# A change to a kernel

A Trainium2 kernel in raw Bass. Each change is traced through the code before it is run; then its result is given, and at the end why.

## The inputs

From the reference program:

~~~python
kernel_name = 'mk_vit_tower_d2_tok_img768_r4_1c9512'
~~~

The reference program's inputs, by name, type and shape:

~~~text
x: float32 [16, 3, 96, 96]
L0_tok_W_proj: float32 [192, 768]
L0_tok_b_proj: float32 [192]
L0_attn_gamma: float32 [192]
L0_attn_beta: float32 [192]
L0_attn_w_qkv: float32 [192, 2304]
L0_attn_w_out: float32 [768, 192]
L0_attn_b_out: float32 [192]
L0_ffn_w_in: float32 [1024, 192]
L0_ffn_g_in: float32 [192]
L0_ffn_w_out: float32 [192, 512]
L0_ffn_g_out: float32 [512]
L1_attn_qkv_weight: float32 [576, 192]
L1_attn_q_bias: float32 [192]
L1_attn_v_bias: float32 [192]
L1_attn_proj_weight: float32 [192, 192]
L1_attn_proj_bias: float32 [192]
L1_attn_ttt_lr_weight: float32 [12, 1, 192]
L1_attn_ttt_lr_bias: float32 [12, 1]
L1_attn_ttt_norm_weight: float32 [12, 16]
L1_attn_ttt_norm_bias: float32 [12, 16]
L1_attn_W1: float32 [12, 16, 16]
L1_attn_b1: float32 [12, 1, 16]
L1_ffn_gate_w: float32 [8, 192]
L1_ffn_w13: float32 [8, 1024, 192]
L1_ffn_w2: float32 [8, 192, 512]
L1_ffn_norm_w: float32 [8, 192]
~~~

## The kernel

This version passes the check below. Parts that the changes do not touch are left out, as marked.

~~~python
import math
from contextlib import ExitStack
import numpy as np
import concourse.bass as bass
from concourse import mybir
F32, BF16, F16, U32 = mybir.dt.float32, mybir.dt.bfloat16, mybir.dt.float16, mybir.dt.uint32
ALU, ACT, AX = mybir.AluOpType, mybir.ActivationFunctionType, mybir.AxisListType
B, NP, D = 16, 36, 192
T = B * NP
CPP = 768
KC = CPP // 128
NT = -(-T // 128)
HF = D // 2
# ... lines 14 to 17 left out
TH, TD = 12, 16
G3 = 3
TT = -(-B // G3)
TR = G3 * NP
E, CAP = 8, int(math.ceil(1.25 * 2 * T / 8))
SH = CAP // 2
PARTS = ((0, 0), (0, 1), (1, 0))
# ... lines 25 to 31 left out
NROW = _at
def rows_of(i):
    return min(128, T - 128 * i)
def tower(nc, d, out):
    ctx = ExitStack()
    with ctx:
        def sb(name, shape, dt=F32):
            return ctx.enter_context(nc.sbuf_tensor(name, shape, dt))
        def sem(name):
            return ctx.enter_context(nc.semaphore(name))
        bank = [ctx.enter_context(nc.psum_tensor(f"bank{i}", [128, 512], F32)) for i in range(8)]
        v_scr = nc.dram_tensor("v_scratch", (T, AH * 2 * AD), F16).ap()
        V_W, K_W, WQKV_W = B * HP * 128, HP * B * 72, 2 * 3 * AH * AD
        arenaV = sb("arena_v", [128, V_W])
        arenaK = sb("arena_k", [128, K_W + WQKV_W])
# ... lines 47 to 61 left out
        arena = sb("arena_2", [128, A2W])
        def carve(at, *dims, rows=128, dt=F32):
            n = int(np.prod(dims))
            w = n if dt == F32 else (n + 1) // 2
            assert at[0] + w <= A2W, (at, w)
            v = arena[0:rows, at[0]:at[0] + w]
            at[0] += w
            if dt != F32:
                v = v.bitcast(dt)
            if len(dims) == 2:
                v = v.rearrange("p (a b) -> p a b", a=dims[0])
            if len(dims) == 3:
                v = v.rearrange("p (a b c) -> p a b c", a=dims[0], b=dims[1])
            if len(dims) == 4:
                v = v.rearrange("p (a b c e) -> p a b c e", a=dims[0], b=dims[1], c=dims[2])
            return v
        at = [0]
# ... lines 79 to 87 left out
        at = [KC * T]
# ... lines 89 to 94 left out
        xiT = carve(at, 2, T, rows=HF, dt=BF16)
        at = [0]
# ... lines 97 to 121 stand in the diff
            v = arenaK[0:rows, o_w7:o_w7 + 2 * n].bitcast(F16).rearrange("p (x j n) -> p x j n", x=2, j=2)
# ... lines 123 to 130 stand in the diff
        oh = carve(at, 2, NT, CAP, dt=F16)
        ohT = carve(at, 2, 2, T, rows=SH, dt=F16)
# ... lines 133 to 150 left out
        xnT = sb("xnT", [HF, 2, TT * TR])
        xnp = xnT[:, :, :].rearrange("p j n -> p (j n)").bitcast(F16).rearrange("p (x j n) -> p x j n", x=2, j=2)
        rows = sb("rows", [128, NROW])
        def row(name, r=128):
# ... lines 155 to 161 stand in the diff
        iota = sb("iota", [128, CAP], F16)
# ... lines 163 to 169 stand in the diff
        woraw = stage_a[:, 0:HP * D].rearrange("p (k n) -> p k n", k=HP)
        wiq, w2q = sb("wiq", [HF, 2, 2 * FH], BF16), sb("w2q", [128, 4, D], BF16)
        wa = sb("wa", [HF, 2, 2 * D])
# ... lines 173 to 175 left out
        bdw1 = sb("bdw1", [HF + 1, 2, HF])
        wpj = sb("wpj", [HF, 2, D])
        gateT = sb("gateT", [HF, 2, E])
        st, mv = sb("st", [128, NT, 6]), sb("mv", [128, NT, 2])
        arg, rs, half_ = sb("arg", [128, 2 * NT]), sb("rs", [128, 2 * NT]), sb("mhalf", [128, 2 * NT])
# ... lines 181 to 185 left out
        hv = [arenaV[0:TR, tail + TT * TH * n:tail + TT * TH * (n + 1)] for n in range(6)]
# ... lines 187 to 197 left out
        dve_s, act_s, pool_s = sem("dve_step"), sem("act_step"), sem("pool_step")
        ln_arg, ln_pow, ln_x = sem("ln_arg"), sem("ln_pow"), sem("ln_x")
        ld = {}
        def loaded(name):
            if name not in ld:
                ld[name] = sem(f"loaded_{name}")
            return ld[name]
        zeroed, idb_made = sem("zeroed"), sem("identity_bf16")
        v_stored, vbd_loaded = sem("v_stored"), [sem(f"v_of_pair{p}_loaded") for p in range(PAIRS)]
        exped, rinved, normed, hbias = sem("exped"), sem("rinved"), sem("normed"), sem("hbias")
        x_round, q_ready, yg_done, sq_done, arg2, pow2, y_round, yi_done = (sem(n) for n in (
            "xi_rounded", "xi_quantised", "y_times_g", "ysq_done", "y_arg", "y_pow", "y_rounded", "yi_quantised"))
        wq_part, wq_sum, wq_done = sem("weight_sums"), sem("weights_rounded"), sem("weights_quantised")
        bdw1_done = sem("bdw1_done")
        ehi_loaded = [sem(f"expert{e}_hi_loaded") for e in range(E)]
        elo_loaded = [sem(f"expert{e}_lo_loaded") for e in range(E)]
        negated = sem("expert_hi_negated")
        x_hi, x_lo, wv_hi, wv_lo, wqk_hi, wqk_lo, wo_hi, wo_lo = (sem(n) for n in (
# ... lines 216 to 228 stand in the diff
            "onehot", "onehotT", "z_split", "act_hi", "act_lo", "y_split", "moe_combined"))
        fin, stored = sem("output_ready"), sem("output_stored")
        use, count = {}, [0] * 8
        ring = [0, list(range(8))]
        def plan(*key, at=None):
            if at is None:
                at = ring[1][ring[0] % len(ring[1])]
                ring[0] += 1
            use[key] = (at, count[at])
            count[at] += 1
# ... lines 239 to 274 left out
        for i in range(NT):
            plan("x1T", i)
        for n in range(2):
# ... lines 278 to 296 stand in the diff
        for i in range(NT):
            plan("x2T", i)
# ... lines 299 to 315 left out
        def claim(eng, *key):
            b, n = use[key]
            if n:
                eng.wait_ge(free[b], n)
            return bank[b]
        def wait_full(eng, *key):
            b, n = use[key]
            eng.wait_ge(full[b], n + 1)
            return bank[b]
        def wait_evac(eng, *key):
            b, n = use[key]
            eng.wait_ge(free[b], n + 1)
        def fills(ins, *key):
            ins.then_inc(full[use[key][0]], 1)
        def frees(ins, *key):
            ins.then_inc(free[use[key][0]], 1)
        class Steps:
            def __init__(self, eng, s):
                self.eng, self.s, self.n = eng, s, 0
            def do(self, ins):
                ins.then_inc(self.s, 1)
                self.n += 1
            def settle(self):
                if self.n:
                    self.eng.wait_ge(self.s, self.n)
            def then(self, ins):
                self.do(ins)
                self.settle()
# ... lines 344 to 350 left out
        def negate_high(act, e):
            act.wait_ge(ehi_loaded[e], 32)
            nc.scalar.activation(w13p[e][:, 1], w13p[e][:, 0], ACT.Copy, scale=-1.0).then_inc(negated, 1)
            nc.scalar.activation(w2p[e][:, 1], w2p[e][:, 0], ACT.Copy, scale=-1.0).then_inc(negated, 1)
        def expert_low(pool, e):
            pool.wait_ge(negated, 2 * e + 2)
            nc.gpsimd.dma_start(w13p[e][:, 1], d["w13"][:, e], accum_op=ALU.add).then_inc(elo_loaded[e], 16)
            nc.gpsimd.dma_start(w2p[e][:, 1], d["w2"][:, e], accum_op=ALU.add).then_inc(elo_loaded[e], 16)
# ... lines 359 to 400 left out
        def _(pe):
            mm, tr = nc.tensor.matmul, nc.tensor.transpose
# ... lines 403 to 521 left out
            pe.wait_ge(bdw1_done, 1)
            pe.wait_ge(loaded("wkn"), 16)
# ... lines 524 to 528 left out
            for i in range(NT):
# ... lines 530 to 537 left out
                bk = claim(pe, "down", i)
                for m in range(4):
# ... lines 540 to 550 stand in the diff
                        for m, (a_, w_) in enumerate(PARTS):
                            for j in range(2):
# ... lines 553 to 558 stand in the diff
                    for m, (a_, w_) in enumerate(PARTS):
                        for j in range(2):
# ... lines 561 to 629 stand in the diff
                wait_evac(pe, "x2T", i)
# ... lines 631 to 635 left out
            pe.wait_ge(loaded("gateT"), 16)
# ... lines 637 to 644 left out
            pe.wait_ge(loaded("tri"), 16)
# ... lines 646 to 697 left out
            def down(e):
# ... lines 699 to 732 left out
        def _(dve):
# ... lines 734 to 815 left out
            def ttt_weights():
                for name in ("w1s", "bd", "wvT", "wa", "bmask"):
                    dve.wait_ge(loaded(name), 16)
# ... lines 819 to 826 left out
                        st_.do(ins)
# ... lines 828 to 834 stand in the diff
                st_.do(v.tensor_scalar(b1m[:], b1m[:], 1.0 / TD, None, ALU.mult))
# ... lines 836 to 842 left out
                v.tensor_copy(bdw1[HF:HF + 1, :, :].rearrange("p j n -> p (j n)"), b1c[HF:HF + 1, :]).then_inc(bdw1_done, 1)
# ... lines 844 to 915 left out
            for s in range(NT + 4):
# ... lines 917 to 935 left out
                if 0 <= s - 1 < NT:
# ... lines 937 to 940 left out
                    st_.do(v.tensor_reduce(am2[0:r, i:i + 1], sg[0:r, i % 4, :], AX.X, ALU.max, apply_absolute_value=True))
                if s == 3:
# ... lines 943 to 949 stand in the diff
                    bk = wait_full(dve, "down", i)
                    frees(v.scalar_tensor_tensor(out=h[0:r, i, :], in0=bk[0:r, 0:D], scalar=c2[0:r, i:i + 1], in1=h[0:r, i, :],
                                                 op0=ALU.mult, op1=ALU.add), "down", i)
                    wait_evac(dve, "down", i)
# ... lines 954 to 957 left out
            for i in range(NT):
                r = rows_of(i)
                bk = wait_full(dve, "x1T", i)
                dve.wait_ge(x1_hi, i + 1)
                frees(v.tensor_tensor(xnp[:, 1, :, 128 * i:128 * i + r], bk[0:HF, 0:256].rearrange("p (j n) -> p j n", j=2)[:, :, 0:r],
                                      xnp[:, 0, :, 128 * i:128 * i + r], ALU.subtract), "x1T", i)
            NH3 = 3 * TH
            def heads(ap, n):
                return ap[:, n * NH3:(n + 1) * NH3]
            def flat(x, n):
# ... lines 968 to 1027 stand in the diff
                                         z.rearrange("p t (h c) -> p t h c", c=TD),
                                         r_.rearrange("p (t h) -> p t h", h=TH).unsqueeze(3).broadcast_to([TR, 3, TH, TD]), ALU.mult))
# ... lines 1030 to 1039 left out
                dve.wait_ge(tt_sig, n + 1)
                st_.do(v.scalar_tensor_tensor(out=heads(hv[5], n), in0=r_, scalar=-1.0 / (TD * NP),
                                              in1=sig[:, 3 * n:3 * n + 3, :].rearrange("p t h -> p (t h)"), op0=ALU.mult, op1=ALU.mult))
                st_.then(v.tensor_tensor(sq, xh, bc(heads(hv[4], n)), ALU.mult))
# ... lines 1044 to 1097 stand in the diff
                bk = wait_full(dve, "proj", i)
                frees(v.tensor_tensor(h[0:r, i, :], bk[0:r, 0:D], h[0:r, i, :], ALU.add), "proj", i)
# ... lines 1100 to 1104 left out
            for i in range(NT):
                r = rows_of(i)
# ... lines 1107 to 1113 stand in the diff
            wait_evac(dve, "logits")
# ... lines 1115 to 1119 left out
            v.tensor_tensor(wts[:, :, 0], top[:, :, 1], top[:, :, 0], ALU.subtract).then_inc(lam, 1)
            st_.settle()
            st_.then(v.tensor_copy(topf[:], topi[:]))
            dve.wait_ge(loaded("iota8"), 16)
# ... lines 1124 to 1227 left out
        def _(act):
            st_ = Steps(act, act_s)
            a = nc.scalar.activation
            def table(function):
                act.wait_ge(pool_s, 1)
                st_.then(a(warm[:, :], half_[:, 0:1], function, scale=-1.0))
# ... lines 1234 to 1242 left out
            for i in range(NT):
                r = rows_of(i)
                bk = wait_full(act, "xnT", i)
                for j in range(2):
                    ins = a(xnT[:, j, 128 * i:128 * i + r], bk[0:HF, 128 * j:128 * j + r], ACT.Identity,
                            scale=cols[:, j:j + 1], bias=cols[:, 2 + j:3 + j])
# ... lines 1249 to 1276 left out
            for s in range(PAIRS + 3):
# ... lines 1278 to 1287 left out
                if 0 <= p < PAIRS:
# ... lines 1289 to 1291 left out
                    a(P16[:, p % 2, 0, :], P[:, p % 3, :], ACT.Copy).then_inc(p_hi, 1)
                p = s - 3
                if 0 <= p < PAIRS:
                    bk = wait_full(act, "PV", p)
                    a(aoT[:, 0, :, 72 * p:72 * p + 72], bk[:, 0:432].rearrange("p (h q) -> p h q", h=HP),
                      ACT.Copy).then_inc(ao_hi, 1)
                if s == 4:
                    act.wait_ge(loaded("woT"), 16)
# ... lines 1300 to 1309 stand in the diff
                    act.wait_ge(x_round, i + 1)
                    a(xi[0:r, i, :], xc[0:r, i, :], ACT.Identity, bias=nmagic[0:r, 0:1]).then_inc(q_ready, 1)
# ... lines 1312 to 1317 left out
            for s in range(NT + 3):
# ... lines 1319 to 1324 left out
                if 0 <= s - 1 < NT:
# ... lines 1326 to 1329 left out
                    a(junk[0:r, :], y[0:r, i % 3, :], ACT.Square, accum_out=ssq[0:r, i:i + 1]).then_inc(sq_done, 1)
                if 0 <= s - 3:
                    i, r = s - 3, rows_of(s - 3)
                    bk = wait_full(act, "yiT", i)
                    if i >= 2:
                        wait_full(act, "down", i - 2)
                    frees(a(yiT[:, i % 2, :, 0:r], bk[:, :].bitcast(BF16)[:, 0:512].rearrange("p (m n) -> p m n", m=4)[:, :, 0:r],
                            ACT.Copy), "yiT", i)
                if 0 <= s - 2 < NT:
                    i, r = s - 2, rows_of(s - 2)
                    act.wait_ge(y_round, i + 1)
# ... lines 1341 to 1349 stand in the diff
                    a(wb16[:, 0], wb[:, :, :], ACT.Copy).then_inc(tw_hi, 1)
            for i in range(NT):
                r = rows_of(i)
# ... lines 1353 to 1435 stand in the diff
                if i == 0:
# ... lines 1437 to 1439 left out
            for i in range(NT):
                r = rows_of(i)
                act.wait_ge(xs_f, i + 1)
                a(xsp[0:r, 0, i, :], xs[0:r, i, :], ACT.Copy).then_inc(xs_hi, 1)
# ... lines 1444 to 1475 left out
        def _(pool):
# ... lines 1477 to 1491 left out
            def weight_low(n, w, w16):
                pool.wait_ge(tw_hi, n + 1)
                g.tensor_tensor(w16[:, 1], w[:, :, :], w16[:, 0], ALU.subtract).then_inc(tw_lo, 1)
# ... lines 1495 to 1503 left out
            g.memset(arenaV[0:72, :], 0.0).then_inc(zeroed, 1)
            pool.wait_ge(ln_x, NT)
            pool.wait_ge(loaded("rows"), 16)
# ... lines 1507 to 1512 left out
            for p in range(PAIRS):
                pool.wait_ge(rinved, p + 1)
                pv = P[:, p % 3, :].rearrange("p (h k) -> p h k", k=NP)
                g.tensor_tensor(pv, pv, ri[:, p % 2, :].unsqueeze(2).broadcast_to([128, AH, NP]), ALU.mult).then_inc(normed, 1)
                if p == 4:
                    pool.wait_ge(wo_hi, 1)
                    g.tensor_tensor(woT[:, 1], woraw, woT[:, 0], ALU.subtract).then_inc(wo_lo, 1)
            expert_high(pool, 0)
# ... lines 1521 to 1527 stand in the diff
                if s < NT:
                    i, r = s, rows_of(s)
                    wait_evac(pool, "up", i)
                    g.tensor_tensor(sg[0:r, i % 4, :], y[0:r, i % 3, :], row("g_out", r), ALU.mult).then_inc(yg_done, 1)
# ... lines 1532 to 1571 stand in the diff
                ins = g.tensor_tensor(h[0:r, i, :], h[0:r, i, :], row("pb", r), ALU.add)
# ... lines 1573 to 1578 stand in the diff
                pool.wait_ge(ln_arg, 3 * NT + i + 1)
                both = [x[0:r, :].rearrange("p (x n) -> p x n", x=2)[:, :, i] for x in (rs, arg, half_)]
                g.tensor_tensor(both[0], both[1], both[2], ALU.pow).then_inc(ln_pow, 1)
                if i == 1:
                    wait_full(pool, "proj", NT - 1)
                    st_.then(g.memset(lg[:], 0.0))
                    g.memset(posf[:], 0.0).then_inc(zeroed, 1)
# ... lines 1586 to 1590 left out
def laid_out(x):
# ... lines 1592 to 1595 left out
    rows = [x["L1_attn_v_bias"], x["L0_tok_b_proj"], x["L1_attn_ttt_lr_bias"].reshape(-1), x["L0_attn_b_out"], x["L0_ffn_g_in"],
# ... lines 1597 to 1601 left out
    return {
# ... lines 1603 to 1611 left out
        "wa": tiles(qkv[0:2 * D].T, HF),
# ... lines 1613 to 1616 left out
        "wpj": tiles(x["L1_attn_proj_weight"].T, HF),
# ... lines 1618 to 1623 left out
        "tri": np.triu(np.ones((128, 128)), 1).astype(np.float16),
        "iota": c(np.broadcast_to(np.arange(CAP), (128, CAP)).astype(np.float16)),
# ... lines 1626 to 1632 stand in the diff
    import concourse.bacc as _bacc
    from concourse.bass_utils import run_bass_kernel_spmd as _run
# ... lines 1635 to 1643 left out
~~~

## The check

Each version is built for the chip and then run in the instruction-level simulator with its race detector on. The run must end, and the outputs must be finite and agree with the reference within bounds. A version can fail by a data race, a semaphore race, a deadlock, NaN or inf, wrong values, a read of memory that it has not written, or a refusal by the build. The simulator fills memory that was never written with NaN and refuses most reads of bytes that still belong to an earlier tile.

## Change 1, to the kernel above

~~~diff
--- before.py
+++ after.py
@@ -97,25 +97,13 @@
         CZ = carve(at, TT, 2 * D + TH, rows=TR)
         XH = carve(at, TT, D, rows=TR)
         GG = carve(at, TT, D, rows=TR)
-        o_sq = at[0]
         SQ = carve(at, TT, D, rows=TR)
-        G16 = carve([o_sq], TT, 2, D, rows=TR, dt=F16)
-        E16 = carve([TT * (2 * D + TH)], TT, 2, D, rows=TR, dt=F16)
+        E32 = XH
         zT = CZ[0:HF, :, 0:2 * TR].rearrange("p t (j n) -> p t j n", j=2)
-        K16 = carve(at, 3, 2, D, rows=TR, dt=F16)
-        KM_N, PAD = 2 * G3 * 2 * (HF + 1), 32
-        KM_W = (KM_N + PAD) // 2
-        o_km = at[0]
-        at[0] += TT * KM_W
-        Kmf = [arena[0:TR, o_km + t * KM_W:o_km + (t + 1) * KM_W].bitcast(F16) for t in range(TT)]
-        Km = [f[:, 0:KM_N].rearrange("p (x b j n) -> p x b j n", x=2, b=G3, j=2) for f in Kmf]
-        q16 = carve(at, 2, 2, TT * TR, rows=HF + 1, dt=F16)
-        qtb = carve(at, 2, TT * TR, rows=HF)
+        Km = carve(at, TT * G3, 2, HF + 1, rows=TR)
+        q32 = carve(at, 2, TT * TR, rows=HF + 1)
         Wt = carve(at, 2, 2, G3 * HF, rows=HF + 1)
-        W_N = 2 * 2 * G3 * HF
-        W16f = carve(at, 2, W_N + PAD, rows=HF + 1, dt=F16)
-        W16 = [W16f[:, u, 0:W_N].rearrange("p (x j n) -> p x j n", x=2, j=2) for u in range(2)]
-        sqf, sq16 = carve(at, 2, 2 * TR, rows=HF), carve(at, 2, 2, 2 * TR, rows=HF, dt=F16)
+        sqf = carve(at, G3, 2, TR, rows=HF)
         o_w7 = 3 * (EW13 + EW2)
         def weight_parts(n, rows=HF):
             nonlocal o_w7
@@ -123,8 +111,6 @@
             o_w7 += 2 * n
             return v
         wa16, wb16 = weight_parts(2 * D), weight_parts(2 * D + TH)
-        wpj16, base16 = weight_parts(D), weight_parts(HF, HF + 1)
-        base16f = arenaK[0:HF + 1, o_w7 - 2 * HF:o_w7 + PAD // 2].bitcast(F16)
         at = [0]
         xs = carve(at, NT, D)
         xsp = carve(at, 2, NT, D, dt=F16)
@@ -155,7 +141,6 @@
             o, n = ROWS[name]
             return rows[0:r, o:o + n]
         cols = sb("cols", [HF, 10])
-        qbt = sb("qbt", [HF, 2])
         nw = sb("nw", [HF, 2, E])
         idf, idb, idh = sb("idf", [128, 128]), sb("idb", [128, 128], BF16), sb("idh", [128, 128], F16)
         tri, ones16 = sb("tri", [128, 128], F16), sb("ones16", [128, 128], F16)
@@ -163,7 +148,7 @@
         iota8 = sb("iota8", [128, E])
         slot = sb("slot", [SH, 2])
         bmask = sb("bmask", [TR, G3])
-        hsel = sb("hsel", [HF, 2, TH], F16)
+        hsel = sb("hsel", [HF, 2, TH])
         bd = sb("bd", [HF + 1, HF])
         stage_a, stage2 = sb("stage_a", [128, 4 * FH]), sb("stage2", [128, 4, D])
         stage13 = stage_a[0:HF, :].rearrange("p (j n) -> p j n", j=2)
@@ -216,13 +201,10 @@
             "patch_hi", "patch_lo", "wv_hi", "wv_lo", "wqk_hi", "wqk_lo", "wo_hi", "wo_lo"))
         xn_hi, xn_lo, q_hi, k_hi, v_hi, p_hi, p_lo, ao_hi = (sem(n) for n in (
             "xn_hi", "xn_lo", "q_hi", "k_hi", "v_hi", "p_hi", "p_lo", "ao_hi"))
-        tt_sq, tt_var, tt_sqrt, tt_sig, tt_g, tt_ghi, tt_glo = (sem(n) for n in (
-            "ttt_square", "ttt_var", "ttt_sqrt", "ttt_sigmoid", "ttt_grad", "ttt_grad_hi", "ttt_grad_lo"))
-        tw_hi, tw_lo, x1_hi, k1_hi, km_hi, km_lo, q1_hi = (sem(n) for n in (
-            "ttt_weight_hi", "ttt_weight_lo", "ttt_x_hi", "ttt_k_hi", "ttt_k_masked_hi", "ttt_k_masked_lo", "ttt_q_hi"))
-        w_hi, w_lo, z_copied, sq_lo, e_done, o_done, o_hi, o_lo = (sem(n) for n in (
-            "ttt_w_hi", "ttt_w_lo", "ttt_z_copied", "ttt_zsq_lo", "ttt_rstd_spread",
-            "ttt_out", "ttt_out_hi", "ttt_out_lo"))
+        tt_sq, tt_var, tt_rstd, tt_sig, tt_g = (sem(n) for n in (
+            "ttt_square", "ttt_var", "ttt_rstd", "ttt_sigmoid", "ttt_grad"))
+        tw_hi, tw_lo, x1_hi = (sem(n) for n in ("ttt_weight_hi", "ttt_weight_lo", "ttt_x_hi"))
+        z_squared, e_done, o_done = (sem(n) for n in ("ttt_z_squared", "ttt_rstd_spread", "ttt_out"))
         mk_done, pos_done, lam, ex1, cw_done, xs_f, xs_hi, xs_done = (sem(n) for n in (
             "mask_done", "pos_done", "logit_gap", "gap_exp", "cw_done", "xs_scaled", "xs_hi", "xs_lo"))
         oh_done, oht_done, z_done, acth, act_done, yp_done, moe_combined = (sem(n) for n in (
@@ -278,19 +260,21 @@
             for key in ("B", "A"):
                 for t in range(3 * n, 3 * n + 3):
                     plan(key, t)
-        for j in range(2):
-            for n in range(2):
-                plan("Q", j, n)
-        for t in range(TT + 3):
-            if t < TT:
-                plan("gW", t, 0)
-                plan("gW", t, 1)
-            if 0 <= t - 2 < TT:
-                plan("Z", t - 2)
-            if 0 <= t - 3:
-                plan("var", t - 3)
-        for t in range(TT):
-            plan("R", t)
+            if n == 0:
+                for j in range(2):
+                    for m in range(2):
+                        plan("Q", j, m)
+        for n in range(2):
+            for t in range(3 * n, 3 * n + 4):
+                if t < 3 * n + 3:
+                    plan("gW", t, 0)
+                    plan("gW", t, 1)
+                if t >= 3 * n + 1:
+                    plan("Z", t - 1)
+            plan("var", n)
+        for n in range(2):
+            for j in range(2):
+                plan("R", n, j)
         for i in range(NT):
             plan("proj", i)
         plan("logits")
@@ -540,11 +524,11 @@
                     ins = mm(bk[0:r, 0:D], yiT[:, i % 2, m, 0:r], w2q[:, m, :], start=m == 0, stop=m == 3)
                 fills(ins, "down", i)
             x_transposed("x1T", 1)
-            pe.wait_ge(tw_lo, 4)
+            pe.wait_ge(tw_lo, 2)
             pe.wait_ge(zeroed, 3)
             for i in range(NT):
                 wait_evac(pe, "x1T", i)
-            for grp in range(2):
+            def ttt_linear(grp):
                 for key, w, o, n in (("B", wb16, 0, 2 * D + TH), ("A", wa16, D, D)):
                     for t in range(3 * grp, 3 * grp + 3):
                         bk = claim(pe, key, t)
@@ -553,6 +537,7 @@
                                 ins = mm(bk[0:TR, 0:n], xnp[:, a_, j, TR * t:TR * t + TR], w[:, w_, j, o:o + n],
                                          start=m + j == 0, stop=m == 2 and j == 1)
                         fills(ins, key, t)
+            ttt_linear(0)
             for jo in range(2):
                 for n in range(2):
                     bk = claim(pe, "Q", jo, n)
@@ -561,69 +546,62 @@
                             ins = mm(bk[0:HF, 0:288], wa16[:, w_, j, HF * jo:HF * jo + HF], xnp[:, a_, j, 288 * n:288 * n + 288],
                                      start=m + j == 0, stop=m == 2 and j == 1)
                     fills(ins, "Q", jo, n)
+            ttt_linear(1)
             pe.wait_ge(loaded("hsel"), 16)
-            for t in range(TT + 3):
-                if t < TT:
-                    pe.wait_ge(tt_glo, t // 3 + 1)
-                    pe.wait_ge(km_hi, t + 1)
-                    pe.wait_ge(km_lo, t + 1)
+            pe.wait_ge(zeroed, 4)
+            def weight_gradient(t):
+                pe.wait_ge(tt_g, t // 3 + 1)
+                wait_evac(pe, "A", t)
+                for j in range(2):
+                    bk = claim(pe, "gW", t, j)
+                    for b in range(G3):
+                        ins = mm(bk[0:HF + 1, HF * b:HF * b + HF], Km[:, G3 * t + b, j, :], GG[:, t, HF * j:HF * j + HF],
+                                 start=True, stop=True)
+                    fills(ins, "gW", t, j)
+            def new_state(u):
+                if u == 0:
+                    pe.wait_ge(bdw1_done, 2)
                     for j in range(2):
-                        bk = claim(pe, "gW", t, j)
-                        for b in range(G3):
-                            for n, (k_, g_) in enumerate(PARTS):
-                                o = ((k_ * G3 + b) * 2 + j) * (HF + 1)
-                                ins = mm(bk[:, HF * b:HF * b + HF], Kmf[t][:, o:o + 128], G16[:, t, g_, HF * j:HF * j + HF],
-                                         start=n == 0, stop=n == 2)
-                        fills(ins, "gW", t, j)
-                u = t - 2
-                if 0 <= u < TT:
-                    if u == 0:
-                        for j in range(2):
-                            for n in range(2):
-                                wait_evac(pe, "Q", j, n)
-                    pe.wait_ge(w_lo, u + 1)
-                    bk = claim(pe, "Z", u)
+                        for n in range(2):
+                            wait_evac(pe, "Q", j, n)
+                for j in range(2):
+                    wait_evac(pe, "gW", u, j)
+                bk = claim(pe, "Z", u)
+                for j in range(2):
+                    mm(bk[0:HF, TR * j:TR * j + TR], bdw1[:, j, :], q32[:, j, TR * u:TR * u + TR], start=True, stop=False)
+                    images = min(G3, B - G3 * u)
+                    for b in range(images):
+                        c = TR * u + NP * b
+                        ins = mm(bk[0:HF, TR * j + NP * b:TR * j + NP * b + NP], Wt[:, u % 2, j, HF * b:HF * b + HF],
+                                 q32[:, j, c:c + NP], start=False, stop=b == images - 1)
+                fills(ins, "Z", u)
+            for n in range(2):
+                for t in range(3 * n, 3 * n + 4):
+                    if t < 3 * n + 3:
+                        weight_gradient(t)
+                    if t >= 3 * n + 1:
+                        new_state(t - 1)
+                bk = claim(pe, "var", n)
+                for t in range(3):
+                    pe.wait_ge(z_squared, 3 * n + t + 1)
                     for j in range(2):
-                        for n, (w_, q_) in enumerate(PARTS):
-                            o = (w_ * 2 + j) * HF
-                            mm(bk[:, TR * j:TR * j + TR], base16f[:, o:o + 128], q16[:, q_, j, TR * u:TR * u + TR],
-                               start=n == 0, stop=False)
-                        images = min(G3, B - G3 * u)
-                        for b in range(images):
-                            for n, (w_, q_) in enumerate(PARTS):
-                                c = TR * u + NP * b
-                                o = ((w_ * 2 + j) * G3 + b) * HF
-                                ins = mm(bk[:, TR * j + NP * b:TR * j + NP * b + NP], W16f[:, u % 2, o:o + 128],
-                                         q16[:, q_, j, c:c + NP], start=False, stop=b == images - 1 and n == 2)
-                    fills(ins, "Z", u)
-                u = t - 3
-                if u >= 0:
-                    bk = claim(pe, "var", u)
-                    wait_evac(pe, "Z", u)
-                    pe.wait_ge(sq_lo, u + 1)
-                    for x in range(2):
-                        for j in range(2):
-                            ins = mm(bk[0:TR, 0:TH], sq16[:, u % 2, x, TR * j:TR * j + TR], hsel[:, j, :],
-                                     start=x + j == 0, stop=x + j == 2)
-                    fills(ins, "var", u)
-            for t in range(TT):
-                pe.wait_ge(e_done, t // 3 + 1)
-                bk = claim(pe, "R", t)
-                for j in range(2):
-                    for x in range(2):
-                        m = HF if j else 128
-                        ins = mm(bk[0:m, TR * j:TR * j + TR], E16[:, t].rearrange("p x n -> p (x n)")[:, D * x + HF * j:D * x + HF * j + m],
-                                 idh[0:TR, 0:TR],
-                                 start=x == 0, stop=x == 1)
-                fills(ins, "R", t)
-            for i in range(NT):
-                r = rows_of(i)
-                pe.wait_ge(o_lo, 1 if 128 * i + r <= 3 * TR else 2)
+                        ins = mm(bk[0:TR, TH * t:TH * t + TH], sqf[:, t, j, :], hsel[:, j, :], start=j == 0, stop=j == 1)
+                fills(ins, "var", n)
+            for n in range(2):
+                pe.wait_ge(e_done, n + 1)
+                for j in range(2):
+                    bk = claim(pe, "R", n, j)
+                    for t in range(3):
+                        ins = mm(bk[0:HF, TR * t:TR * t + TR], E32[:, 3 * n + t, HF * j:HF * j + HF], idf[0:TR, 0:TR],
+                                 start=True, stop=True)
+                    fills(ins, "R", n, j)
+            pe.wait_ge(loaded("wpj"), 16)
+            for i in range(NT):
+                r = rows_of(i)
+                pe.wait_ge(o_done, 1 if 128 * i + r <= 3 * TR else 2)
                 bk = claim(pe, "proj", i)
-                for m, (a_, w_) in enumerate(PARTS):
-                    for j in range(2):
-                        ins = mm(bk[0:r, 0:D], xnp[:, a_, j, 128 * i:128 * i + r], wpj16[:, w_, j, :],
-                                 start=m + j == 0, stop=m == 2 and j == 1)
+                for j in range(2):
+                    ins = mm(bk[0:r, 0:D], xnT[:, j, 128 * i:128 * i + r], wpj[:, j, :], start=j == 0, stop=j == 1)
                 fills(ins, "proj", i)
             def logits(i):
                 r = rows_of(i)
@@ -828,7 +806,6 @@
                 ins.then_inc(bdw1_done, 1)
                 st_.do(v.tensor_tensor(wb[:, :, 0:D], wa[:, :, D:2 * D], wb[:, :, D:2 * D], ALU.subtract))
                 st_.do(v.tensor_tensor(gam2[:], row("tg", TR), row("tg", TR), ALU.mult))
-                st_.do(v.tensor_tensor(qbt[:], cols[:, 6:8], cols[:, 8:10], ALU.add))
                 st_.do(v.tensor_tensor(rowb[:, 0:D], row("tb", TR), row("vb", TR), ALU.subtract))
                 st_.do(v.tensor_reduce(b1m[:], row("b1", TR).rearrange("p (a b) -> p a b", b=TD), AX.X, ALU.add))
                 st_.settle()
@@ -943,7 +920,7 @@
                     bk = wait_full(dve, "wz")
                     frees(v.tensor_copy(wb[:, :, D:2 * D], bk[0:HF, 0:2 * D].rearrange("p (c n) -> p c n", c=2)), "wz")
                 if s == 7:
-                    dve.wait_ge(tw_hi, 4)
+                    dve.wait_ge(tw_hi, 2)
                     v.tensor_tensor(wb16[:, 1], wb[:, :, :], wb16[:, 0], ALU.subtract).then_inc(tw_lo, 1)
                 if 0 <= s - 4:
                     i, r = s - 4, rows_of(s - 4)
@@ -968,60 +945,27 @@
                 return x[:, 3 * n:3 * n + 3, :].rearrange("p t (h c) -> p (t h) c", c=TD)
             def bc(ap):
                 return ap.unsqueeze(2).broadcast_to([TR, NH3, TD])
-            def rstd(n, k):
-                a, b_, c_ = heads(hv[0], n), heads(hv[1], n), heads(hv[2], n)
-                if k <= 2:
-                    dve.wait_ge(tt_sq, k)
-                    st_.then(v.tensor_reduce(a, flat(SQ, n), AX.X, ALU.add))
-                    v.tensor_scalar(a, a, 1.0 / TD, 1e-6, ALU.mult, ALU.add).then_inc(tt_var, 1)
-                if k == 2:
-                    q_low()
-                    w_step(0)
-                    w_step(1)
-                dve.wait_ge(tt_sqrt, k)
-                st_.then(v.reciprocal(b_, b_))
-                st_.then(v.tensor_tensor(c_, b_, b_, ALU.mult))
-                st_.then(v.tensor_tensor(c_, c_, a, ALU.mult))
-                st_.then(v.tensor_scalar(c_, c_, -0.5, 1.5, ALU.mult, ALU.add))
-                st_.then(v.tensor_tensor(b_, b_, c_, ALU.mult))
-                return b_
             def linear(n):
                 for t in range(3 * n, 3 * n + 3):
                     bk = wait_full(dve, "B", t)
                     frees(v.tensor_tensor(CZ[:, t, :], bk[0:TR, 0:2 * D + TH], rowb[:, :], ALU.add), "B", t)
-                for t in range(3 * n, 3 * n + 3):
-                    bk = wait_full(dve, "A", t)
-                    dve.wait_ge(k1_hi, t + 1)
-                    if t >= 3:
-                        dve.wait_ge(km_lo, t - 2)
-                    frees(v.tensor_tensor(K16[:, t % 3, 1, :], bk[0:TR, 0:D], K16[:, t % 3, 0, :], ALU.subtract), "A", t)
+            def key_variance(n):
+                dve.wait_ge(tt_sq, n + 1)
+                a = heads(hv[0], n)
+                st_.then(v.tensor_reduce(a, flat(SQ, n), AX.X, ALU.add))
+                v.tensor_scalar(a, a, 1.0 / TD, 1e-6, ALU.mult, ALU.add).then_inc(tt_var, 1)
             def w_step(t):
                 for j in range(2):
                     bk = wait_full(dve, "gW", t, j)
                     if t >= 2 and j == 0:
-                        dve.wait_ge(w_lo, t - 1)
-                    frees(v.tensor_tensor(Wt[:, t % 2, j, :].rearrange("p (g n) -> p g n", g=G3),
+                        wait_full(dve, "Z", t - 2)
+                    ins = v.tensor_tensor(Wt[:, t % 2, j, :].rearrange("p (g n) -> p g n", g=G3),
                                           bk[0:HF + 1, 0:G3 * HF].rearrange("p (g n) -> p g n", g=G3),
-                                          bd[:, :].unsqueeze(1).broadcast_to([HF + 1, G3, HF]), ALU.mult), "gW", t, j)
-            def q_low():
-                for jo in range(2):
-                    for m in range(2):
-                        bk = wait_full(dve, "Q", jo, m)
-                        dve.wait_ge(q1_hi, 2 * jo + m + 1)
-                        o = slice(288 * m, 288 * m + 288)
-                        frees(v.scalar_tensor_tensor(out=q16[0:HF, 1, jo, o], in0=bk[0:HF, 0:288], scalar=cols[:, 8 + jo:9 + jo],
-                                                     in1=q16[0:HF, 0, jo, o], op0=ALU.add, op1=ALU.subtract), "Q", jo, m)
-            def rstd_spread(n):
-                wait_evac(dve, "var", 3 * n + 2)
-                r_ = rstd(n, 2 + n + 1)
-                e_ = E16[:, 3 * n:3 * n + 3]
-                rb = r_.rearrange("p (t h) -> p t h", h=TH).unsqueeze(3).broadcast_to([TR, 3, TH, TD])
-                st_.then(v.tensor_copy(e_[:, :, 0, :].rearrange("p t (h c) -> p t h c", c=TD), rb))
-                v.tensor_tensor(e_[:, :, 1, :].rearrange("p t (h c) -> p t h c", c=TD), rb,
-                                e_[:, :, 0, :].rearrange("p t (h c) -> p t h c", c=TD), ALU.subtract).then_inc(e_done, 1)
-            for n in range(2):
-                linear(n)
-                r_ = rstd(n, n + 1)
+                                          bd[:, :].unsqueeze(1).broadcast_to([HF + 1, G3, HF]), ALU.mult)
+                    frees(ins, "gW", t, j)
+            def gradient(n):
+                dve.wait_ge(tt_rstd, n + 1)
+                r_ = heads(hv[1], n)
                 z = CZ[:, 3 * n:3 * n + 3, D:2 * D]
                 xh, gg, sq = flat(XH, n), flat(GG, n), flat(SQ, n)
                 st_.then(v.tensor_tensor(XH[:, 3 * n:3 * n + 3, :].rearrange("p t (h c) -> p t h c", c=TD),
@@ -1044,54 +988,46 @@
                 st_.then(v.tensor_tensor(gg, gg, sq, ALU.subtract))
                 st_.then(v.tensor_tensor(gg, gg, bc(heads(hv[3], n)), ALU.subtract))
                 v.tensor_tensor(gg, gg, bc(heads(hv[5], n)), ALU.mult).then_inc(tt_g, 1)
-                dve.wait_ge(tt_ghi, n + 1)
-                v.tensor_tensor(G16[:, 3 * n:3 * n + 3, 1, :], GG[:, 3 * n:3 * n + 3, :], G16[:, 3 * n:3 * n + 3, 0, :],
-                                ALU.subtract).then_inc(tt_glo, 1)
-            for t in range(TT + 3):
-                if 2 <= t < TT:
-                    w_step(t)
-                u = t - 3
-                if u >= 0:
-                    bk = wait_full(dve, "var", u)
-                    frees(v.tensor_scalar(hv[0][:, TH * u:TH * u + TH], bk[0:TR, 0:TH], 1.0 / TD, 1e-6, ALU.mult, ALU.add), "var", u)
-                u = t - 2
-                if 0 <= u < TT:
-                    dve.wait_ge(z_copied, u + 1)
-                    z = zT[:, u]
-                    f = sqf[:, u % 2, :].rearrange("p (j n) -> p j n", j=2)
-                    st_.then(v.tensor_tensor(f, z, z, ALU.mult))
-                    wait_evac(dve, "Z", u)
-                    v.tensor_tensor(sq16[:, u % 2, 1, :], sqf[:, u % 2, :], sq16[:, u % 2, 0, :], ALU.subtract).then_inc(sq_lo, 1)
-                if t == 7:
-                    rstd_spread(0)
-            rstd_spread(1)
-            for n in range(2):
-                for t in range(3 * n, 3 * n + 3):
-                    bk = wait_full(dve, "R", t)
-                    for j in range(2):
-                        ins = v.scalar_tensor_tensor(out=zT[:, t, j, :], in0=bk[0:HF, TR * j:TR * j + TR], scalar=cols[:, 4 + j:5 + j],
-                                                     in1=zT[:, t, j, :], op0=ALU.mult, op1=ALU.mult)
-                        if j == 0:
-                            st_.do(ins)
-                    frees(ins, "R", t)
-                wait_evac(dve, "R", 3 * n + 2)
-                st_.settle()
+            def state_variance(n):
+                bk = wait_full(dve, "var", n)
+                frees(v.tensor_scalar(heads(hv[0], n), bk[0:TR, 0:NH3], 1.0 / TD, 1e-6, ALU.mult, ALU.add), "var", n)
+            def rstd_spread(n):
+                dve.wait_ge(tt_rstd, 2 + n + 1)
+                rb = heads(hv[1], n).rearrange("p (t h) -> p t h", h=TH).unsqueeze(3).broadcast_to([TR, 3, TH, TD])
+                v.tensor_copy(E32[:, 3 * n:3 * n + 3, :].rearrange("p t (h c) -> p t h c", c=TD), rb).then_inc(e_done, 1)
+            def output(n):
                 g_ = slice(3 * n, 3 * n + 3)
                 for j in range(2):
-                    q_ = qtb[:, j, 3 * TR * n:3 * TR * (n + 1)].rearrange("p (t n) -> p t n", t=3)
-                    ins = v.tensor_tensor(zT[:, g_, j, :], zT[:, g_, j, :], q_, ALU.add)
+                    bk = wait_full(dve, "R", n, j)
+                    ins = v.scalar_tensor_tensor(out=zT[:, g_, j, :], in0=bk[0:HF, 0:3 * TR].rearrange("p (t n) -> p t n", t=3),
+                                                 scalar=cols[:, 4 + j:5 + j], in1=zT[:, g_, j, :], op0=ALU.mult, op1=ALU.mult)
+                    frees(ins, "R", n, j)
+                for j in range(2):
+                    c = slice(3 * TR * n, 3 * TR * (n + 1))
+                    wait_evac(dve, "R", n, j)
+                    ins = v.scalar_tensor_tensor(out=xnT[:, j, c].rearrange("p (t n) -> p t n", t=3),
+                                                 in0=q32[0:HF, j, c].rearrange("p (t n) -> p t n", t=3),
+                                                 scalar=cols[:, 6 + j:7 + j], in1=zT[:, g_, j, :], op0=ALU.add, op1=ALU.add)
                     if j == 0:
                         st_.do(ins)
                 ins.then_inc(o_done, 1)
-                dve.wait_ge(o_done, n + 1)
-                dve.wait_ge(o_hi, n + 1)
-                for j in range(2):
-                    c = slice(3 * TR * n, 3 * TR * (n + 1))
-                    ins = v.tensor_tensor(xnp[:, 1, j, c].rearrange("p (t n) -> p t n", t=3), zT[:, g_, j, :],
-                                          xnp[:, 0, j, c].rearrange("p (t n) -> p t n", t=3), ALU.subtract)
-                    if j == 0:
-                        st_.do(ins)
-                ins.then_inc(o_lo, 1)
+            linear(0)
+            key_variance(0)
+            gradient(0)
+            linear(1)
+            key_variance(1)
+            for t in range(3):
+                w_step(t)
+            gradient(1)
+            state_variance(0)
+            rstd_spread(0)
+            for t in range(3, TT):
+                w_step(t)
+            state_variance(1)
+            rstd_spread(1)
+            for n in range(2):
+                output(n)
+            st_.settle()
             dve.wait_ge(hbias, 2)
             for i in range(NT):
                 r = rows_of(i)
@@ -1107,7 +1043,7 @@
                 v.tensor_scalar(xs[0:r, i, :], h[0:r, i, :], mv[0:r, i, 0:1], rs[0:r, NT + i:NT + i + 1],
                                 ALU.subtract, ALU.mult).then_inc(xs_f, 1)
             bk = wait_full(dve, "logits")
-            dve.wait_ge(zeroed, 6)
+            dve.wait_ge(zeroed, 5)
             st_.do(v.tensor_copy(lg[:, 0:NT - 1, :], bk[:, 0:E * (NT - 1)].rearrange("p (i e) -> p i e", e=E)))
             frees(v.tensor_copy(lg[0:64, NT - 1, :], bk[0:64, E * (NT - 1):E * NT]), "logits")
             st_.settle()
@@ -1300,10 +1236,8 @@
                     a(woT[:, 0], woraw, ACT.Copy).then_inc(wo_hi, 1)
             negate_high(act, 0)
             table(ACT.Silu)
-            for name in ("wa", "wpj"):
-                act.wait_ge(loaded(name), 16)
+            act.wait_ge(loaded("wa"), 16)
             a(wa16[:, 0], wa[:, :, :], ACT.Copy).then_inc(tw_hi, 1)
-            a(wpj16[:, 0], wpj[:, :, :], ACT.Copy).then_inc(tw_hi, 1)
             def xi_quantised(tiles):
                 for i in tiles:
                     r = rows_of(i)
@@ -1341,9 +1275,6 @@
                     if i >= 2:
                         wait_full(act, "yiT", i - 2)
                     a(yi[0:r, i % 2, :], sg[0:r, i % 4, :], ACT.Identity, bias=nmagic[0:r, 0:1]).then_inc(yi_done, 1)
-                if s == 0:
-                    act.wait_ge(bdw1_done, 2)
-                    a(base16[:, 0], bdw1[:, :, :], ACT.Copy).then_inc(tw_hi, 1)
                 if s == 6:
                     wait_evac(act, "wz")
                     act.wait_ge(loaded("lrT"), 16)
@@ -1353,83 +1284,47 @@
                 bk = wait_full(act, "x1T", i)
                 a(xnp[:, 0, :, 128 * i:128 * i + r], bk[0:HF, 0:256].rearrange("p (j n) -> p j n", j=2)[:, :, 0:r],
                   ACT.Copy).then_inc(x1_hi, 1)
-            def k_high(t):
+            def k_masked(t):
                 bk = wait_full(act, "A", t)
-                if t >= 3:
-                    act.wait_ge(km_hi, t - 2)
-                a(K16[:, t % 3, 0, :], bk[0:TR, 0:D], ACT.Copy).then_inc(k1_hi, 1)
+                for b in range(G3):
+                    ins = a(Km[:, G3 * t + b, :, 0:HF], bk[0:TR, 0:D].rearrange("p (j n) -> p j n", j=2), ACT.Copy,
+                            scale=bmask[:, b:b + 1])
+                frees(ins, "A", t)
             def z_square(n):
                 wait_evac(act, "B", 3 * n + 2)
                 a(SQ[:, 3 * n:3 * n + 3, :], CZ[:, 3 * n:3 * n + 3, D:2 * D], ACT.Square).then_inc(tt_sq, 1)
             def rates(n):
                 a(sig[:, 3 * n:3 * n + 3, :], CZ[:, 3 * n:3 * n + 3, 2 * D:], ACT.Sigmoid).then_inc(tt_sig, 1)
-            def roots(k):
-                n = k % 2
-                if k < 2:
-                    act.wait_ge(tt_var, k + 1)
-                else:
-                    for t in range(3 * n, 3 * n + 3):
-                        wait_evac(act, "var", t)
-                a(hv[1][:, n * 36:n * 36 + 36], hv[0][:, n * 36:n * 36 + 36], ACT.Sqrt).then_inc(tt_sqrt, 1)
-            def gradient_high(n):
-                act.wait_ge(tt_g, n + 1)
-                a(G16[:, 3 * n:3 * n + 3, 0, :], GG[:, 3 * n:3 * n + 3, :], ACT.Copy).then_inc(tt_ghi, 1)
-            table(ACT.Sqrt)
+            def z_out(u):
+                bk = wait_full(act, "Z", u)
+                z = bk[0:HF, 0:2 * TR].rearrange("p (j n) -> p j n", j=2)
+                if u >= 3:
+                    wait_full(act, "var", 0)
+                a(sqf[:, u % 3], z, ACT.Square).then_inc(z_squared, 1)
+                frees(a(zT[:, u], z, ACT.Copy), "Z", u)
+            table(ACT.Sigmoid)
+            act.wait_ge(loaded("bmask"), 16)
             z_square(0)
             for t in range(3):
-                k_high(t)
-            roots(0)
+                k_masked(t)
             rates(0)
-            table(ACT.Sqrt)
-            negate_high(act, 1)
-            for t in range(3, 6):
-                k_high(t)
-            gradient_high(0)
-            z_square(1)
-            act.wait_ge(zeroed, 5)
             for j in range(2):
                 for n in range(2):
                     bk = wait_full(act, "Q", j, n)
-                    a(q16[0:HF, 0, j, 288 * n:288 * n + 288], bk[0:HF, 0:288], ACT.Identity, bias=cols[:, 8 + j:9 + j])
-                    a(qtb[:, j, 288 * n:288 * n + 288], bk[0:HF, 0:288], ACT.Identity, bias=qbt[:, j:j + 1]).then_inc(q1_hi, 1)
-                if j == 0:
-                    roots(1)
+                    ins = a(q32[0:HF, j, 288 * n:288 * n + 288], bk[0:HF, 0:288], ACT.Identity, bias=cols[:, 8 + j:9 + j])
+                    frees(ins, "Q", j, n)
+            for t in range(3, 6):
+                k_masked(t)
+            z_square(1)
             rates(1)
-            table(ACT.Sqrt)
-            def w_high(t):
-                wait_evac(act, "gW", t, 0)
-                wait_evac(act, "gW", t, 1)
-                if t >= 2:
-                    wait_full(act, "Z", t - 2)
-                a(W16[t % 2][:, 0], Wt[:, t % 2], ACT.Copy).then_inc(w_hi, 1)
-            def z_high(u):
-                bk = wait_full(act, "Z", u)
-                z = bk[0:HF, 0:2 * TR]
-                a(zT[:, u], z.rearrange("p (j n) -> p j n", j=2), ACT.Copy).then_inc(z_copied, 1)
-                if u >= 2:
-                    wait_full(act, "var", u - 2)
-                frees(a(sq16[:, u % 2, 0, :], z, ACT.Square), "Z", u)
-            w_high(0)
-            w_high(1)
+            negate_high(act, 1)
+            for u in range(3):
+                z_out(u)
             negate_high(act, 2)
-            gradient_high(1)
-            for t in range(2, TT + 2):
-                if t < TT:
-                    w_high(t)
-                z_high(t - 2)
-                if t == 6:
-                    roots(2)
-            roots(3)
+            for u in range(3, TT):
+                z_out(u)
             table(ACT.Exp)
             negate_high(act, 3)
-            for n in range(2):
-                act.wait_ge(o_done, n + 1)
-                for j in range(2):
-                    c = slice(3 * TR * n, 3 * TR * (n + 1))
-                    ins = a(xnp[:, 0, j, c].rearrange("p (t n) -> p t n", t=3), zT[:, 3 * n:3 * n + 3, j, :], ACT.Copy)
-                    if j == 0:
-                        st_.do(ins)
-                ins.then_inc(o_hi, 1)
             for i in range(NT):
                 r = rows_of(i)
                 bk = wait_full(act, "x2T", i)
@@ -1521,7 +1416,6 @@
             for i in range(NT):
                 power(ln_arg, NT + i + 1, i, 0, ln_pow)
             weight_low(0, wa, wa16)
-            weight_low(1, wpj, wpj16)
             for e in range(1, E - 1):
                 expert_high(pool, e)
             for s in range(NT + 1):
@@ -1532,40 +1426,9 @@
                 if s >= 1:
                     power(arg2, s, s - 1, NT, pow2)
             expert_low(pool, 0)
-            weight_low(2, bdw1, base16)
             for i in range(NT):
                 power(ln_arg, 2 * NT + i + 1, i, 0, ln_pow)
             g.memset(xnp[:, :, :, T:], 0.0).then_inc(zeroed, 1)
-            wait_full(pool, "down", NT - 1)
-            st_.do(g.memset(W16f[:, :, W_N:], 0.0))
-            st_.do(g.memset(base16f[:, 4 * HF:], 0.0))
-            st_.settle()
-            for t in range(TT):
-                st_.do(g.memset(Kmf[t][:, KM_N:], 0.0))
-                st_.do(g.memset(Km[t][:, 1, :, :, HF:HF + 1], 0.0))
-                ins = g.tensor_copy(Km[t][:, 0, :, :, HF], bmask[:, :].unsqueeze(2).broadcast_to([TR, G3, 2]))
-                if t < TT - 1:
-                    st_.do(ins)
-            ins.then_inc(zeroed, 1)
-            for t in range(TT):
-                wait_evac(pool, "A", t)
-                for x, done in enumerate((km_hi, km_lo)):
-                    g.tensor_tensor(Km[t][:, x, :, :, 0:HF],
-                                    K16[:, t % 3, x, :].rearrange("p (j n) -> p j n", j=2).unsqueeze(1).broadcast_to([TR, G3, 2, HF]),
-                                    bmask[:, :].unsqueeze(2).unsqueeze(3).broadcast_to([TR, G3, 2, HF]), ALU.mult).then_inc(done, 1)
-                if t == 0:
-                    st_.do(g.memset(qtb[:, :, T:], 0.0))
-                    st_.do(g.memset(q16[:, 1, :, :], 0.0))
-                    st_.then(g.memset(q16[0:HF, 0, :, T:], 0.0))
-                    g.memset(q16[HF:HF + 1, 0, :, :], 1.0).then_inc(zeroed, 1)
-                    pool.wait_ge(zeroed, 5)
-                if t == 2:
-                    expert_low(pool, 1)
-            for t in range(TT):
-                if t == 2:
-                    expert_low(pool, 2)
-                pool.wait_ge(w_hi, t + 1)
-                g.tensor_tensor(W16[t % 2][:, 1], Wt[:, t % 2], W16[t % 2][:, 0], ALU.subtract).then_inc(w_lo, 1)
             pool.wait_ge(ln_x, 2 * NT)
             for i in range(NT):
                 r = rows_of(i)
@@ -1573,6 +1436,28 @@
                 if i < NT - 1:
                     st_.do(ins)
             ins.then_inc(hbias, 1)
+            wait_full(pool, "down", NT - 1)
+            pool.wait_ge(loaded("bmask"), 16)
+            for t in range(TT):
+                st_.do(g.tensor_copy(Km[:, G3 * t:G3 * t + G3, :, HF], bmask[:, :].unsqueeze(2).broadcast_to([TR, G3, 2])))
+            st_.do(g.memset(q32[0:HF, :, T:], 0.0))
+            st_.settle()
+            g.memset(q32[HF:HF + 1, :, :], 1.0).then_inc(zeroed, 1)
+            def head_rstd(k):
+                if k == 0:
+                    pool.wait_ge(zeroed, 4)
+                else:
+                    pool.wait_ge(tt_rstd, k)
+                if k < 2:
+                    pool.wait_ge(tt_var, k + 1)
+                else:
+                    wait_evac(pool, "var", k - 2)
+                o = slice(3 * TH * (k % 2), 3 * TH * (k % 2) + 3 * TH)
+                g.tensor_tensor(hv[1][:, o], hv[0][:, o], half_[0:TR, 0:1].broadcast_to([TR, 3 * TH]), ALU.pow).then_inc(tt_rstd, 1)
+            for k in range(4):
+                head_rstd(k)
+            expert_low(pool, 1)
+            expert_low(pool, 2)
             expert_low(pool, 3)
             for i in range(NT):
                 r = rows_of(i)
@@ -1626,7 +1511,7 @@
         "iota8": c(np.broadcast_to(np.arange(E), (128, E)).astype(np.float32)),
         "slot": np.arange(CAP).reshape(2, SH).T.astype(np.float32).copy(),
         "bmask": (img[:, None] == np.arange(G3)).astype(np.float32),
-        "hsel": c((np.arange(D)[:, None] // TD == np.arange(TH)).astype(np.float16).reshape(2, HF, TH).swapaxes(0, 1)),
+        "hsel": c((np.arange(D)[:, None] // TD == np.arange(TH)).astype(np.float32).reshape(2, HF, TH).swapaxes(0, 1)),
         "bd": np.concatenate([head[:, None] == head[None, :], np.ones((1, HF), bool)]).astype(np.float32),
     }
 def kernel(**inputs):
~~~

### Trace

1. The hunks, in order.
   - Arena: G16, E16, K16, qtb, W16f, sq16 go. E32 aliases XH. Km and q32 become fp32.
   - wpj16, base16 and qbt go; hsel becomes fp32.
   - Semaphores: tt_rstd, z_squared replace the square-root and high/low ones; tw_hi/tw_lo end at 2.
   - Bank plan: Q moves between the two linear groups, `var` has one bank per n, `R` one per (n, j).
   - PE: `ttt_linear`, `weight_gradient`, `new_state`, new var/R/proj matmuls.
   - DVE: `key_variance`, `gradient`, `state_variance`, `rstd_spread`, `output`; the logits wait on zeroed becomes 5.
   - ACT: `k_masked`, `z_out` (two activations per Z bank).
   - Pool: hbias earlier, new memsets, `head_rstd` with pow; host hsel becomes fp32.

2. Sizes. T=576, NT=5, TT=6, TR=108. CZ takes 6·396=2376 words, and XH, GG, SQ 1152 each, to 5832. Km 18·2·97=3492 reaches 9324, q32 1296 reaches 10620, Wt 1152 reaches 11772, sqf 648 reaches 12420. The old layout was larger: K16 576, Km 3588, q16 1296 and qtb 1296 ahead of Wt already give 12588. Space is no concern.

3. Counts. The xnp memset remains zeroed 3, the q32 ones memset becomes 4, and posf becomes 5, which DVE awaits. tw_hi comes from wa and wb, so 2 is reachable; tw_lo gets one from Pool's `weight_low(0, ...)` and one from DVE, so PE's `tw_lo, 2` is met. `bdw1_done, 2` moves from ACT to PE's `new_state(0)`, before bdw1 is read directly. These agree.

4. Does the pipeline block? PE runs B0-2, A0-2, four Q, B3-5, A3-5. DVE linear(0) frees B0-2; ACT squares z after B2 is evacuated, masks K for A0-2, computes rates(0), then evacuates Q. Pool head_rstd(0) follows zeroed 4 and tt_var 1. DVE gradient(0) needs tt_rstd 1 and tt_sig 1, both produced, then linear(1) frees B3-5. PE's gW0 waits tt_g 1 and A0 evacuated. DVE w_step(0) follows key_variance(1), which needs z_square(1), after k_masked(3..5); PE has already filled those A tiles. w_step(2) waits Z0 full, which PE issues before gW2. For the last group, z_out(3) waits var(0), which needs z_squared 3. No cycle appears.

5. Bank order. The planned sequence is gW0 (two), gW1 (two), Z0, gW2 (two), Z1, Z2, var0, gW3 (two), gW4 (two), Z3, gW5 (two), Z4, Z5, var1, R00, R01, R10, R11. PE claims in the same order. Accumulation: `new_state` issues a start matmul over 108 columns per j, then per-image additions without start; the second j's start clears bits only after the first j's sums are complete. In var each t's pair finishes before the next start. The PSUM page of the Trainium skill says that start clears bits, not data, so the earlier columns survive.

6. Legality. Pool's pow reads hv and half_ in SBUF only. fp32 matmul operands include q32/Wt/bdw1 with 97 rows, and E32 against idf with 108 rows. q32's row 96 starts at partition 96. Output width of the new fp32 matmuls is at most 324 fp32, inside one bank. The removed 128-wide pads are not read any more.

7. Aliases. E32 over XH: is XH still read when rstd_spread(0) writes? gradient(0) finished before tt_g 1, and var(0) lies behind that, so tt_rstd 3 closes it. zT over CZ: Z0 follows gW0, which waits tt_g 1; Z3 follows gW3, which waits tt_g 2. The gradient reads of CZ therefore precede the overwrites. sqf slot 0 reused at u=3: `wait_full(act, "var", 0)` closes it. xnT overwriting xnp: all linear matmuls precede R on PE, so the reads are over.

8. Who orders the zT write for DVE? ACT issues
   `a(sqf[:, u % 3], z, ACT.Square).then_inc(z_squared, 1)` then
   `frees(a(zT[:, u], z, ACT.Copy), "Z", u)`.
   The increment that says zT is written is free[Z bank]. The former PE code had `wait_evac(pe, "Z", u)` before var, and DVE had one too, plus z_copied. The new PE code waits only z_squared. DVE's output(n) reads zT[:, g_, j, :] after `wait_full(dve, "R", n, j)`.

9. For u=0..2, Copy(2) precedes Square(3) in ACT's FIFO, but output(0) is reached through R(0, j), after PE's var(1), which waits z_squared 6. Square(5) comes after Copy(0..4) on ACT, so taking its increment as covering the earlier copies leaves u=0..4 ordered.

10. For u=5: Square(5) raises z_squared to 6, and Copy(5) is issued after it. The chain is z_squared 6 → PE var(1) → DVE state_variance(1) → Pool head_rstd(3), tt_rstd 4 → DVE rstd_spread(1), e_done 2 → PE R(1, j) → DVE output(1). No link waits on anything ACT issues after Square(5).

11. Could a bank claim supply it? Z5's bank must be reclaimed before R10 is filled. After Z5 come var1, R00, R01, R10, R11, five plans. With the printed `ring = [0, list(range(8))]` the next use of Z5's bank is the eighth plan after it, a proj tile. Lines 239 to 274 might change the ring and are left out; the printed ring has eight. Z5's evacuation is thus first awaited by a proj claim on PE, which DVE meets only in the later proj loop. Expert-related increments (negated) that ACT issues after Square(5) go to Pool's expert_low, after head_rstd(3), and do not reach DVE's output.

12. So ACT's write of zT[:, 5] and DVE's in-place read/write of zT[:, 3:6] in output(1) have no ordering. In time the copy is likely done long before, so the values would be right; the race detector works on ordering. Other places: Wt's reuse waits Z t-2 full; GG and Km are covered by tt_g, the A evacuation and zeroed 4; proj waits o_done and wpj; q32's read in output follows the Q evacuation PE awaited.

13. Forecast: the counts, banks and aliases hold, and no cycle is seen. The fault is the lost wait on Z's evacuation for u=5, an unordered ACT write against a DVE access of the same SBUF bytes, present on every schedule. A data race report is expected, unless an unseen line narrows the ring.

Verdict before the run: it fails with a data race (chance of passing: 20 in 100).

### Result

The version failed with a data race.

~~~text
RaceCondition: Single-core race (core 0)
READ(arena_2) without proper synchronization with prior op WRITE(arena_2) which is Activation instruction #194, but this READ is only synchronized with Activation instructions through #193.
Prior Instruction I-4640 : ACT Activation out=[dt.float32@arena_2_set+1980:[[16000, 96], [1, 216]]] in=[dt.float32@bank3_set:[[512, 96], [1, 216]], 0, 1, 0] func=ActivationFunctionType.Copy  update:S[bank3_evacuated]++1
Current Instruction I-3824 : DVE TensorScalarPtr wait:S[bank7_filled]>=19 out=[dt.float32@arena_2_set+1188:[[16000, 96], [396, 3], [1, 108]]] in=[dt.float32@bank7_set:[[512, 96], [1, 324]], dt.float32@cols_set+4:[[10, 96], [1, 1]], dt.float32@arena_2_set+1188:[[16000, 96], [396, 3], [1, 108]]] op0=AluOpType.mult reverse0=False op1=AluOpType.mult reverse1=False apply_transpose=False is_tensor_scalar_addr=False is_scalar_tensor_tensor=True is_tensor_tensor_scan=False negate_second_output=False  update:S[bank7_evacuated]++1
~~~

## Trying a fix

Step 10 found this: the prior write, Activation #194 at offset 1980 = 5·396, is Copy into zT[:, 5], raising bank3_evacuated; I-3824 at 1188 = 3·396 is output(1)'s read, synchronized through #193. DVE must await Z's evacuation before touching each group's zT, hence in output.

~~~diff
--- before.py
+++ after.py
@@ -998,4 +998,5 @@
             def output(n):
                 g_ = slice(3 * n, 3 * n + 3)
+                wait_evac(dve, "Z", 3 * n + 2)
                 for j in range(2):
                     bk = wait_full(dve, "R", n, j)
~~~

The added wait counts the increment attached to Copy of the group's last Z tile, so every zT write in that group precedes DVE's in-place update. z_out waits for nothing that output produces, hence no cycle. No count or space changes, and later increments of that bank follow a claim of Z. The main risk is a second race hidden by this report, perhaps around arena reuse in lines left out. Chance of passing: 80 in 100.

The patched version passed the check.

The run confirms that this one wait removes the reported race and that no second fault was hidden behind it; the patched version was not run on a chip. The patch cures the fault. "DVE must await Z's evacuation" for "each group's zT" is too strong: `output(0)` was already ordered by Square(3) to Square(5), so its wait adds no needed order, and a PE wait on Z's evacuation before filling var(1) would also serve. Nothing of the change is given up.

## Why change 1 failed

The deciding rule, from the message and the code, is that an increment on a compute instruction vouches for its own instruction and for earlier compute instructions on its engine, not for a later one. Before the change, `z_copied`, raised by the Copy into `zT` itself, and `wait_evac(pe, "Z", u)` and `wait_evac(dve, "Z", u)` ordered that write before DVE's use of it. After it, the path to `output(1)` starts from `z_squared`, which the Square ahead of the Copy raises.

A chip lacks the same edge. The Copy is next in ACT's queue while the other path crosses several engines, so stale data is improbable but not excluded.

The trace in hindsight. The forecast was right, and steps 8 to 10 decided it. Step 11 rested on left-out lines for the bank ring. The first result supports it: Z5 is in bank 3 and R(1, 0) in bank 7, four plans later, as the count var1, R00, R01, R10 gives. That settles the doubt about a narrower ring freeing Z5's bank before this read. Step 9's finding that `output(0)` is already ordered agrees with the report naming the second group.

To carry over. When a helper issues two instructions on one engine and a change leaves its consumers waiting only on the first one's semaphore, follow the last trip to each reader or writer of the second one's output, because no later trip's increment covers it.
